# A change to a kernel

A Trainium2 kernel in Tile for eight cores. Each change is traced through the code before it is run; then its result is given, and at the end why.

## The inputs

From the reference program:

~~~python
kernel_name = 'mk_prb_d1_jaxref_r4_4f3c0f'
~~~

The reference program's inputs, by name, type and shape, before any split over the cores:

~~~text
L0_attn_x: bfloat16 [8, 1024, 256]
L0_attn_Wq: bfloat16 [256, 256]
L0_attn_Wk: bfloat16 [256, 256]
L0_attn_Wv: bfloat16 [256, 256]
L0_attn_Eq: bfloat16 [129, 16]
L0_attn_Ek: bfloat16 [129, 16]
L0_attn_Ev: bfloat16 [129, 16]
L0_ffn_w_router: bfloat16 [256, 8]
L0_ffn_wi: bfloat16 [8, 256, 1024]
L0_ffn_wo: bfloat16 [8, 1024, 256]
~~~

## The kernel

This version passes the check below.

~~~python
import concourse.bass as bass
from concourse import mybir
BF = mybir.dt.bfloat16
F32 = mybir.dt.float32
I32 = mybir.dt.int32
U32 = mybir.dt.uint32
ALU = mybir.AluOpType
ACTF = mybir.ActivationFunctionType
AX = mybir.AxisListType
RW = 32 * 192 + 64
def input_shard_spec():
    return {"L0_attn_x": (("core_a", "core_b", "hbm"), None, None)}
def kernel(tc, ins, outs):
    from contextlib import ExitStack
    nc = tc.nc
    V, S, G, PE = nc.vector, nc.scalar, nc.gpsimd, nc.tensor
    x_d = ins["L0_attn_x"]
    out = outs[0]
    load = [0.0, 0.0]
    def mm(o, lhsT, rhs, start=True, stop=True, par=1):
        n = 1
        for d in rhs.shape[1:]:
            n *= d
        k, m = lhsT.shape[0], 1
        for d in lhsT.shape[1:]:
            m *= d
        load[0] += n * k * m / 16384
        load[1] += max(n * 0.513 / par, 28.5)
        return PE.matmul(o, lhsT=lhsT, rhs=rhs, start=start, stop=stop, skip_group_check=True)
    scr0 = nc.dram_tensor("scr0", [256, 16], BF, kind="Internal")
    scr1 = nc.dram_tensor("scr1", [256, 16], BF, kind="Internal")
    xbuf = nc.dram_tensor("xbuf", [1024, 256], BF, kind="Internal")
    ebuf = nc.dram_tensor("ebuf", [1024, 256], BF, kind="Internal")
    skw = {(g, s): nc.dram_tensor(f"skw{g}{s}", [128, RW], BF, kind="Internal") for g in range(4) for s in "qk"}
    es = ExitStack()
    with es:
        base = es.enter_context(tc.sbuf_pool(name="base", bufs=1))
        lgp = es.enter_context(tc.psum_pool(name="lgp", bufs=2))
        pop = es.enter_context(tc.psum_pool(name="pop", bufs=1))
        msp = es.enter_context(tc.psum_pool(name="msp", bufs=3))
        def bank(name="mb"):
            return msp.tile([128, 512], F32, name=name, tag="mb")
        mo = ExitStack()
        mpool = mo.enter_context(tc.sbuf_pool(name="mpool", bufs=1, side="right"))
        eo_ = ExitStack()
        early = eo_.enter_context(tc.sbuf_pool(name="early", bufs=1, side="right"))
        xt = base.tile([128, 8, 256], BF, name="xt")
        xv = x_d[0].rearrange("(t p) d -> p t d", p=128)
        for c in range(4):
            nc.sync.dma_start(out=xt[:, 2 * c:2 * c + 2, :], in_=xv[:, 2 * c:2 * c + 2, :])
        Er, Eb = {}, {}
        for nm in ("q", "k", "v"):
            d = ins["L0_attn_E" + nm]
            Er[nm] = early.tile([128, 16], BF, name="Er" + nm)
            nc.scalar.dma_start(out=Er[nm][:], in_=d[0:128, :])
            Eb[nm] = early.tile([128, 2, 16], BF, name="Eb" + nm)
            nc.scalar.dma_start(out=Eb[nm][:, 0, :], in_=d[0:1, :].partition_broadcast(128))
            nc.scalar.dma_start(out=Eb[nm][:, 1, :], in_=d[128:129, :].partition_broadcast(128))
        Er1q = early.tile([128, 16], BF, name="Er1q")
        nc.scalar.dma_start(out=Er1q[:], in_=ins["L0_attn_Eq"][1:129, :])
        Wraw = {}
        for nm in ("q", "k", "v"):
            Wraw[nm] = early.tile([128, 2, 256], BF, name="W" + nm)
            nc.sync.dma_start(out=Wraw[nm][:], in_=ins["L0_attn_W" + nm][:, :].rearrange("(k p) e -> p k e", p=128))
        wr = early.tile([128, 2, 8], BF, name="wr")
        nc.sync.dma_start(out=wr[:], in_=ins["L0_ffn_w_router"][:, :].rearrange("(k p) e -> p k e", p=128))
        ident = base.tile([128, 128], BF, name="ident")
        identL = base.tile([128, 128], BF, name="identL")
        identR = base.tile([128, 128], BF, name="identR")
        ones = base.tile([128, 128], BF, name="ones")
        triu = base.tile([128, 128], BF, name="triu")
        anti = base.tile([128, 128], BF, name="anti")
        iota_e = base.tile([128, 8], F32, name="iota_e")
        mneg = {s: base.tile([128, 128], BF, name="mneg" + s) for s in "qk"}
        zero = base.tile([128, 128], BF, name="zero")
        V.memset(ones[:], 1.0)
        V.memset(zero[:], 0.0)
        G.affine_select(out=ident[:], in_=ones[:], pattern=[[-1, 128]], compare_op=ALU.is_equal, fill=0.0,
                        base=0, channel_multiplier=1)
        G.affine_select(out=anti[:], in_=ones[:], pattern=[[1, 128]], compare_op=ALU.is_equal, fill=0.0,
                        base=-127, channel_multiplier=1)
        G.memset(mneg["q"][:], -1.0)
        G.memset(mneg["k"][:], -1.0)
        G.affine_select(out=mneg["q"][:], in_=mneg["q"][:], pattern=[[1, 128]], compare_op=ALU.is_ge, fill=0.0,
                        base=-127, channel_multiplier=1)
        G.affine_select(out=mneg["k"][0:64], in_=mneg["k"][0:64], pattern=[[1, 128]], compare_op=ALU.is_ge, fill=0.0,
                        base=-63, channel_multiplier=1)
        G.affine_select(out=mneg["k"][64:128], in_=mneg["k"][64:128], pattern=[[1, 128]], compare_op=ALU.is_ge,
                        fill=0.0, base=-127, channel_multiplier=1)
        G.affine_select(out=triu[:], in_=ones[:], pattern=[[1, 128]], compare_op=ALU.is_ge, fill=0.0,
                        base=0, channel_multiplier=-1)
        G.iota(iota_e[:], pattern=[[128, 8]], base=0, channel_multiplier=0, allow_small_or_imprecise_dtypes=True)
        V.memset(identL[:], 0.0)
        V.memset(identR[:], 0.0)
        V.tensor_copy(identL[0:64, 0:64], ident[0:64, 0:64])
        V.tensor_copy(identR[64:128, 64:128], ident[64:128, 64:128])
        pidx = base.tile([128, 1], I32, name="pidx")
        pmod = base.tile([128, 1], I32, name="pmod")
        rowc = base.tile([128, 2], F32, name="rowc")
        G.iota(pidx[:], pattern=[[0, 1]], base=0, channel_multiplier=1)
        V.tensor_single_scalar(pmod[:], pidx[:], 31, op=ALU.bitwise_and)
        V.tensor_scalar(rowc[:, 0:1], pmod[:], 17.0, None, op0=ALU.is_equal)
        V.tensor_scalar(rowc[:, 1:2], pmod[:], 16.0, None, op0=ALU.is_equal)
        A = {nm: base.tile([128, 4, 1024], BF, name="A" + nm) for nm in ("q0", "q1", "k0", "k1")}
        Vt = [base.tile([128, 8, 288], BF, name=f"V{i}") for i in range(2)]
        EVT = base.tile([128, 256, 16], BF, name="EVT")
        EVC = base.tile([128, 64, 2, 16], BF, name="EVC")
        OT = base.tile([128, 4, 1024], BF, name="OT")
        OTp = base.tile([128, 4, 1024], BF, name="OTp")
        TK = base.tile([128, 128], BF, name="TK")
        TQ = base.tile([128, 128], BF, name="TQ")
        NB = 2
        bqs = [base.tile([128, 4, 832], BF, name=f"bq{i}") for i in range(NB)]
        bks = [base.tile([128, 4, 832], BF, name=f"bk{i}") for i in range(NB)]
        for b in bks:
            V.memset(b[64:128, :, 0:64], 0.0)
            V.memset(b[0:64, :, 768:832], 0.0)
        pp_ = es.enter_context(tc.sbuf_pool(name="pp_", bufs=3))
        pw_ = es.enter_context(tc.sbuf_pool(name="pw_", bufs=1))
        PW = [{"d": pw_.tile([128, 128, 4, 4, 4], BF, name="PWd"), "c": pw_.tile([128, 64, 4, 4, 4], BF, name="PWc")}, None]
        G.memset(PW[0]["c"][64:128, :, 0], 0.0)
        RVTs = [pw_.tile([128, 64, 16], BF, name=f"RVT{i}") for i in range(2)]
        st_ = ExitStack()
        stp = st_.enter_context(tc.sbuf_pool(name="stp", bufs=1))
        stgs = [stp.tile([128, 64 + 16 * 192], BF, name=f"stg{i}") for i in range(3)]
        for s_ in stgs:
            V.memset(s_[:, 0:64], 0.0)
            V.memset(s_[:, 64:].rearrange("p (n c) -> p n c", c=192)[:, :, 128:192], 0.0)
        for i in range(2):
            V.memset(Vt[i][:, :, 0:272].rearrange("p t (h d) -> p t h d", d=17)[:, :, :, 16:17], 1.0)
            V.memset(Vt[i][:, :, 272:288], 0.0)
        st = early.tile([128, 8, 6], F32, name="st")
        mv = early.tile([128, 8, 2], F32, name="mv")
        rstd = early.tile([128, 8], F32, name="rstd")
        nmr = early.tile([128, 8], F32, name="nmr")
        epst = early.tile([128, 1], F32, name="epst")
        V.memset(epst[:], 1e-5)
        for t in range(8):
            V.bn_stats(st[:, t, :], xt[:, t, :])
            V.bn_aggr(mv[:, t, :], st[:, t, :])
        S.activation(rstd[:], mv[:, :, 1], ACTF.Ln, bias=epst[:])
        S.activation(rstd[:], rstd[:], ACTF.Exp, scale=-0.5)
        V.scalar_tensor_tensor(nmr[:], mv[:, :, 0], -1.0, rstd[:], op0=ALU.mult, op1=ALU.mult)
        xh = mpool.tile([128, 8, 256], BF, name="xh")
        xhT = early.tile([128, 2, 1024], BF, name="xhT")
        xlT = early.tile([128, 2, 1024], BF, name="xlT")
        Wp = {}
        for nm in ("q", "k"):
            Wp[nm] = early.tile([128, 2, 16, 32], BF, name="Wp" + nm)
            G.memset(Wp[nm][:], 0.0)
            for k in range(2):
                G.tensor_copy(Wp[nm][:, k, :, 0:16], Wraw[nm][:, k, :].rearrange("p (h d) -> p h d", d=16))
        Dd = {}
        for nm in ("q", "k", "v"):
            Dd[nm] = early.tile([128, 2, 16], BF, name="D" + nm)
            for i in range(2):
                V.tensor_tensor(Dd[nm][:, i, :], Er[nm][:], Eb[nm][:, i, :], op=ALU.subtract)
        Dq1 = early.tile([128, 16], BF, name="Dq1")
        V.tensor_tensor(Dq1[:], Er1q[:], Eb["q"][:, 0, :], op=ALU.subtract)
        ppt = early.tile([128, 2, 16], F32, name="ppt")
        pdf = early.tile([128, 2, 16], F32, name="pdf")
        ppr = early.tile([128, 2], F32, name="ppr")
        V.tensor_tensor(ppt[:, 0, :], Dd["q"][:, 0, :], Dd["k"][:, 0, :], op=ALU.mult)
        for a, nm in enumerate("qk"):
            V.tensor_tensor(pdf[:, a, :], Eb[nm][:, 1, :], Eb[nm][:, 0, :], op=ALU.subtract)
        V.tensor_tensor(ppt[:, 1, :], pdf[:, 0, :], pdf[:, 1, :], op=ALU.mult)
        V.reduce_sum(ppr[:], ppt[:], axis=AX.X)
        V.tensor_tensor(ppr[:, 0:1], ppr[:, 0:1], ppr[:, 1:2], op=ALU.subtract)
        Ds = early.tile([128, 2, 4, 32], BF, name="Ds")
        V.memset(Ds[:], 0.0)
        V.tensor_copy(Ds[:, 0, :, 0:16], Dd["k"][:, 1:2, :].to_broadcast([128, 4, 16]))
        V.tensor_copy(Ds[:, 1, :, 0:16], Dq1[:].unsqueeze(1).to_broadcast([128, 4, 16]))
        V.tensor_copy(Ds[:, 0, :, 17:18], ppr[:, 0:1].unsqueeze(1).to_broadcast([128, 4, 1]))
        for n, (tab, mov) in enumerate(((TK, anti), (TQ, ident))):
            tp = bank("tp")
            mm(tp[:, 0:128], Ds[:, n, :, :], mov[:])
            V.tensor_copy(tab[:], tp[:, 0:128])
        bvec = base.tile([128, 4], F32, name="bvec")
        bp = bank("bp")
        for a, nm in enumerate(("q", "k")):
            ebs = early.tile([128, 2, 4, 32], BF, name="Ebs" + nm)
            V.memset(ebs[:], 0.0)
            for i in range(2):
                V.tensor_copy(ebs[:, i, :, 0:16], Eb[nm][:, i:i + 1, :].to_broadcast([128, 4, 16]))
                mm(bp[:, 2 * a + i:2 * a + i + 1], ebs[0:1, i, :, :], ones[0:1, 0:1])
        for i in range(2):
            V.tensor_tensor(bvec[:, i:i + 1], bp[:, i:i + 1], rowc[:, 0:1], op=ALU.add)
            V.tensor_tensor(bvec[:, 2 + i:3 + i], bp[:, 2 + i:3 + i], rowc[:, 1:2], op=ALU.subtract)
        for t in range(8):
            V.tensor_scalar(xh[:, t, :], xt[:, t, :], mv[:, t, 0:1], rstd[:, t:t + 1], op0=ALU.subtract, op1=ALU.mult)
        ev = 0
        for hf in range(2):
            for k in range(2):
                tp = bank("tp")
                for tt in range(4):
                    t = hf * 4 + tt
                    mm(tp[:, tt * 128:(tt + 1) * 128], xh[:, t, k * 128:(k + 1) * 128], ident[:])
                (S.copy if k else V.tensor_copy)(xhT[:, k, hf * 512:(hf + 1) * 512], tp[:])
        def proj(g):
            for a, nm in enumerate(("k", "q")):
                b0 = 2 if nm == "k" else 0
                for hf in range(2):
                    pj = bank("pj")
                    for k in range(2):
                        mm(pj[:], Wp[nm][:, k, 4 * g:4 * g + 4, :], xhT[:, k, hf * 512:(hf + 1) * 512], k == 0, k == 1)
                    for i in range(2):
                        dst = A[nm + str(i)][:, g, hf * 512:(hf + 1) * 512]
                        bv = bvec[:, b0 + i:b0 + i + 1]
                        if i == 0:
                            S.activation(dst, pj[:], ACTF.Identity, bias=bv)
                        else:
                            V.tensor_scalar(dst, pj[:], bv, None, op0=ALU.add)
        for g in range(4):
            proj(g)
        for t in range(8):
            pj = bank("pj")
            for k in range(2):
                mm(pj[:, 0:256], xhT[:, k, t * 128:(t + 1) * 128], Wraw["v"][:, k, :], k == 0, k == 1)
            for i in range(2):
                V.tensor_tensor(Vt[i][:, t, 0:272].rearrange("p (h d) -> p h d", d=17)[:, :, 0:16],
                                pj[:, 0:256].rearrange("p (h d) -> p h d", d=16),
                                Eb["v"][:, i:i + 1, :].to_broadcast([128, 16, 16]), op=ALU.add)
        def ev_tables():
            zt = early.tile([128, 16], BF, name="zt")
            V.memset(zt[:], 0.0)
            nc.sync.dma_start(out=scr0[0:128, :], in_=zt[:])
            nc.sync.dma_start(out=scr0[128:256, :], in_=Dd["v"][:, 0, :])
            nc.sync.dma_start(out=scr1[0:128, :], in_=Dd["v"][:, 1, :])
            nc.sync.dma_start(out=scr1[128:256, :], in_=zt[:])
            G.memset(EVC[:], 0.0)
            for i, sc in enumerate((scr0[:, :], scr1[:, :])):
                er = early.tile([128, 128, 16], BF, name="er")
                nc.sync.dma_start(out=er[:], in_=bass.AP(tensor=sc.tensor, offset=sc.offset + 16,
                                                         ap=[[16, 128], [16, 128], [1, 16]]))
                for c4 in range(4):
                    tp = bank("tp")
                    mm(tp[:], anti[:], er[:, c4 * 32:c4 * 32 + 32, :])
                    S.copy(EVT[:, i * 128 + c4 * 32:i * 128 + c4 * 32 + 32, :],
                           tp[:].rearrange("p (c d) -> p c d", d=16))
            G.tensor_copy(EVC[64:128, :, 0, :], EVT[64:128, 192:256, :])
            G.tensor_copy(EVC[0:64, :, 1, :], EVT[0:64, 0:64, :])
        idx = mpool.tile([128, 2, 8], U32, name="idx")
        pk = mpool.tile([128, 2, 8], F32, name="pk")
        zx = mpool.tile([128, 256], BF, name="zx")
        V.memset(zx[:], 0.0)
        nc.sync.dma_start(out=xbuf[:, :].rearrange("(p n) d -> p n d", n=8), in_=zx[:].unsqueeze(1).to_broadcast([128, 8, 256]))
        def router():
            for t2 in range(4):
                tp = bank("tp")
                for tt in range(2):
                    t = t2 * 2 + tt
                    xf = early.tile([128, 256], F32, name="xf", bufs=2)
                    xl = early.tile([128, 256], BF, name="xl", bufs=2)
                    G.tensor_scalar(xf[:], xt[:, t, :], mv[:, t, 0:1], rstd[:, t:t + 1],
                                    op0=ALU.subtract, op1=ALU.mult)
                    G.tensor_tensor(xl[:], xf[:], xh[:, t, :], op=ALU.subtract)
                    for k in range(2):
                        mm(tp[:, k * 256 + tt * 128:k * 256 + (tt + 1) * 128], xl[:, k * 128:(k + 1) * 128], ident[:])
                yield
                V.tensor_copy(xlT[:, :, t2 * 256:(t2 + 1) * 256], tp[:].rearrange("p (k l) -> p k l", k=2))
            yield
            lgs = early.tile([128, 8, 8], F32, name="lgs")
            m8 = early.tile([128, 8, 8], F32, name="m8")
            rp = bank("rp")
            for t in range(8):
                for n, (src, k) in enumerate(((xhT, 0), (xhT, 1), (xlT, 0), (xlT, 1))):
                    mm(rp[:, t * 8:t * 8 + 8], src[:, k, t * 128:(t + 1) * 128], wr[:, k, :], n == 0, n == 3)
            V.tensor_copy(lgs[:], rp[:, 0:64].rearrange("p (t e) -> p t e", e=8))
            for t in range(8):
                V.max(m8[:, t, :], lgs[:, t, :])
            mk = early.tile([128, 2, 8, 8], BF, name="mk")
            for kk in range(2):
                V.tensor_tensor(mk[:, kk], lgs[:], m8[:, :, kk:kk + 1].to_broadcast([128, 8, 8]), op=ALU.is_equal)
            pr = early.tile([128, 8, 8], F32, name="pr")
            ssum = early.tile([128, 8], F32, name="ssum")
            V.tensor_tensor(pr[:], lgs[:], m8[:, :, 0:1].to_broadcast([128, 8, 8]), op=ALU.subtract)
            S.activation(pr[:], pr[:], ACTF.Exp)
            V.reduce_sum(ssum[:], pr[:], axis=AX.X)
            V.reciprocal(ssum[:], ssum[:])
            V.tensor_tensor(pr[:], pr[:], ssum[:].unsqueeze(2).to_broadcast([128, 8, 8]), op=ALU.mult)
            yield
            yield
            cp = bank("cp")
            mkf = mk[:].rearrange("p k t e -> p (k t) e")
            mm(cp[:, 0:128], triu[:], mk[:].rearrange("p k t e -> p (k t e)"), True, False)
            for s in range(15):
                mm(cp[:, (s + 1) * 8:128], ones[:], mkf[:, s:s + 1, :].to_broadcast([128, 15 - s, 8]), False, s == 14)
            cm = early.tile([128, 3, 2, 8, 8], F32, name="cm")
            rd = early.tile([128, 3, 2, 8], F32, name="rd")
            V.tensor_tensor(cm[:, 0], cp[:, 0:128].rearrange("p (k t e) -> p k t e", k=2, t=8), mk[:], op=ALU.mult)
            for kk in range(2):
                V.tensor_tensor(cm[:, 1, kk], mk[:, kk], iota_e[:].unsqueeze(1).to_broadcast([128, 8, 8]), op=ALU.mult)
                V.tensor_tensor(cm[:, 2, kk], mk[:, kk], pr[:], op=ALU.mult)
            V.reduce_sum(rd[:].rearrange("p a k t -> p (a k t)"), cm[:].rearrange("p a k t e -> p (a k t) e"), axis=AX.X)
            V.tensor_copy(pk[:], rd[:, 2])
            ovf = early.tile([128, 2, 8], F32, name="ovf")
            V.tensor_scalar(ovf[:], rd[:, 0], 128.5, 4096.0, op0=ALU.is_gt, op1=ALU.mult)
            V.scalar_tensor_tensor(ovf[:], rd[:, 0], -1.0, ovf[:], op0=ALU.add, op1=ALU.add)
            V.tensor_tensor(idx[:], ovf[:], rd[:, 1], op=ALU.add)
            sent = []
            for kk in range(2):
                for t in range(8):
                    d = G.indirect_dma_start(out=xbuf[:, :], out_offset=bass.IndirectOffsetOnAxis(ap=idx[:, kk, t:t + 1], axis=0),
                                             in_=xh[:, t, :], in_offset=None, bounds_check=1023, oob_is_err=False)
                    for p in sent:
                        tc.declare_no_dep(d.ins, p, reason="every token copy has a slot of its own")
                    sent.append(d.ins)
        wts = {}
        def load_wi(e):
            w = wpool.tile([128, 2, 1024], BF, name="wi")
            nc.sync.dma_start(out=w[:], in_=ins["L0_ffn_wi"][e].rearrange("(k p) f -> p k f", p=128))
            wts["i", e] = w
        def load_wo(e):
            w = wpool.tile([128, 8, 256], BF, name="wo")
            nc.sync.dma_start(out=w[:], in_=ins["L0_ffn_wo"][e].rearrange("(k p) f -> p k f", p=128))
            wts["o", e] = w
        def moe():
            hst = mpool2.tile([128, 4, 8, 128], BF, name="hst")
            gth = mpool2.tile([128, 8, 2, 256], BF, name="gth")
            G.memset(gth[:], 0.0)
            load_wi(0)
            for eb in range(2):
                for e in range(4 * eb, 4 * eb + 4):
                    if e % 4 < 3:
                        load_wi(e + 1)
                    xs = wpool.tile([128, 256], BF, name="xs")
                    nc.sync.dma_start(out=xs[:], in_=xbuf[e * 128:(e + 1) * 128, :])
                    gp = bank("gp")
                    for k in range(2):
                        mm(gp[:, k * 128:(k + 1) * 128], xs[:, k * 128:(k + 1) * 128], ident[:])
                    ein = wpool.tile([128, 2, 128], BF, name="ein")
                    V.tensor_copy(ein[:], gp[:, 0:256].rearrange("p (k c) -> p k c", k=2))
                    yield
                    wi = wts["i", e]
                    for hf in range(2):
                        hp = bank("hp")
                        for ff in range(4):
                            f = hf * 4 + ff
                            for k in range(2):
                                mm(hp[:, ff * 128:(ff + 1) * 128], wi[:, k, f * 128:(f + 1) * 128], ein[:, k, :],
                                   k == 0, k == 1)
                        V.tensor_copy(hst[:, e % 4, hf * 4:hf * 4 + 4, :], hp[:].rearrange("p (f c) -> p f c", f=4))
                        yield
                load_wo(4 * eb)
                for e2 in range(4):
                    S.activation(hst[:, e2], hst[:, e2], ACTF.Gelu_apprx_tanh)
                if eb == 0:
                    load_wi(4)
                for e in range(4 * eb, 4 * eb + 4):
                    if e % 4 < 3:
                        load_wo(e + 1)
                    ep = bank("ep")
                    for f in range(8):
                        mm(ep[:, 0:256], hst[:, e % 4, f, :], wts["o", e][:, f, :], f == 0, f == 7)
                    eo = wpool.tile([128, 256], BF, name="eo")
                    V.tensor_copy(eo[:], ep[:, 0:256])
                    nc.sync.dma_start(out=ebuf[e * 128:(e + 1) * 128, :], in_=eo[:])
                    yield
            for t in range(8):
                for kk in range(2):
                    G.indirect_dma_start(out=gth[:, t, kk, :], out_offset=None, in_=ebuf[:, :],
                                         in_offset=bass.IndirectOffsetOnAxis(ap=idx[:, kk, t:t + 1], axis=0),
                                         bounds_check=1023, oob_is_err=False)
            for t in range(8):
                tm = wpool.tile([128, 256], F32, name="tm")
                V.scalar_tensor_tensor(tm[:], gth[:, t, 0, :], pk[:, 0, t:t + 1], xt[:, t, :], op0=ALU.mult, op1=ALU.add)
                V.scalar_tensor_tensor(xt[:, t, :], gth[:, t, 1, :], pk[:, 1, t:t + 1], tm[:], op0=ALU.mult, op1=ALU.add)
            yield
        stn = [0]
        def tables(g):
            if True:
                for s in "qk":
                    src = A["k0"] if s == "q" else A["q0"]
                    tab = TQ if s == "q" else TK
                    for jp in range(2):
                        stg = stgs[stn[0] % 3]
                        stn[0] += 1
                        for th in range(2):
                            kb = [bank("kb") for _ in range(2)]
                            for tt in range(4):
                                T = th * 4 + tt
                                for jj in range(2):
                                    rows = slice(32 * (2 * jp + jj), 32 * (2 * jp + jj) + 32)
                                    mm(kb[jj][:, tt * 128:(tt + 1) * 128], src[rows, g, 128 * T:128 * T + 128], tab[rows, :], par=2)
                            for jj in range(2):
                                for tt in range(4):
                                    n = 64 + (jj * 8 + th * 4 + tt) * 192
                                    c = 127
                                    V.scalar_tensor_tensor(stg[:, n:n + 128], mneg[s][:],
                                                           kb[jj][:, tt * 128 + c:tt * 128 + c + 1],
                                                           kb[jj][:, tt * 128:tt * 128 + 128], op0=ALU.mult, op1=ALU.add)
                            yield
                        d = skw[g, s]
                        if jp == 0:
                            nc.sync.dma_start(out=d[:, 0:64 + 16 * 192], in_=stg[:])
                        else:
                            nc.sync.dma_start(out=d[:, 64 + 16 * 192:RW], in_=stg[:, 64:])
        def skew(d, p0, j0, nj, T0, nT, d0, n):
            a = d[:, :]
            off = a.offset + p0 * (RW - 1) + 63 + (j0 * 8 + T0) * 192 + d0
            return bass.AP(tensor=a.tensor, offset=off, ap=[[RW - 1, 64], [8 * 192, nj], [192, nT], [1, n]])
        bsel = {}
        def load_b(hf, g):
            i = (hf * 4 + g) % NB
            bsel[hf, g] = (bqs[i], bks[i])
            for s, b in (("q", bqs[i]), ("k", bks[i])):
                d = skw[g, s]
                for h in range(2):
                    ps = slice(64 * h, 64 * h + 64)
                    nc.sync.dma_start(out=b[ps, :, 64 * h:64 * h + 768].rearrange("p j (t c) -> p j t c", c=192),
                                      in_=skew(d, 64 * h, 0, 4, 4 * hf, 4, 64 * h, 192))
                if s == "q" and hf == 0:
                    nc.sync.dma_start(out=b[0:64, :, 768:832], in_=skew(d, 0, 0, 4, 4, 1, 0, 64)[:, :, 0])
                if s == "q" and hf == 1:
                    nc.sync.dma_start(out=b[64:128, :, 0:64], in_=skew(d, 64, 0, 4, 3, 1, 192, 64)[:, :, 0])
        def step(g, hf, T, po, first, last):
            lo = hf * 512
            dl = 128 * T
            Tl = T - 4 * hf
            P = pp_.tile([128, 4, 512], BF, name="P")
            bd = min(max(dl + 64, lo), lo + 512)
            pieces = [(i, a, b) for i, a, b in ((0, lo, bd), (1, bd, lo + 512)) if b > a]
            diag = 0 <= Tl < 4
            left = T > 0 and 1 <= Tl <= 4
            right = T < 7 and -1 <= Tl <= 2
            if diag or left or right:
                bq, bk = bsel[hf, g]
            for pair in range(2):
                lg = lgp.tile([128, 2, 512], F32, name="lg", tag="lg")
                js = [(jj, pair * 2 + jj) for jj in range(2)]
                for jj, j in js:
                    rows = slice(32 * j, 32 * j + 32)
                    for n, (i, a, b) in enumerate(pieces):
                        mm(lg[:, jj, a - lo:b - lo], A[f"k{i}"][rows, g, dl:dl + 128], A[f"q{i}"][rows, g, a:b], n == 0, False, 2)
                for jj, j in js:
                    if diag:
                        o = lg[:, jj, dl - lo:dl - lo + 128]
                        mm(o, ident[:], bq[:, j, 192 * Tl + 64:192 * Tl + 192], False, False)
                        mm(o, bk[:, j, 192 * Tl + 64:192 * Tl + 192], ident[:], False, True)
                    if left:
                        mm(lg[:, jj, dl - 64 - lo:dl - lo], identL[:], bq[:, j, 192 * Tl:192 * Tl + 64], False, False)
                    if right:
                        mm(lg[:, jj, dl + 128 - lo:dl + 192 - lo], identR[:], bq[:, j, 192 * Tl + 192:192 * Tl + 256], False, False)
                for jj, j in js:
                    if left:
                        mm(lg[0:64, jj, dl - 64 - lo:dl - lo], bk[:, j, 192 * Tl:192 * Tl + 64], ident[:, 64:128], False, True)
                    if right:
                        mm(lg[64:128, jj, dl + 128 - lo:dl + 192 - lo], bk[:, j, 192 * Tl + 192:192 * Tl + 256],
                           ident[:, 0:64], False, True)
                S.activation(P[:, pair * 2:pair * 2 + 2, :], lg[:], ACTF.Exp, scale=0.25)
            if diag:
                G.tensor_copy(PW[hf]["d"][:, :, Tl, g, :], P[:, :, dl - lo:dl - lo + 128].rearrange("p j l -> p l j"))
            if left:
                with tc.high_priority():
                    V.tensor_copy(PW[hf]["c"][0:64, :, Tl - 1, g, :], P[0:64, :, dl - 64 - lo:dl - lo].rearrange("p j l -> p l j"))
            if right:
                with tc.high_priority():
                    V.tensor_copy(PW[hf]["c"][64:128, :, Tl + 1, g, :], P[64:128, :, dl + 128 - lo:dl + 192 - lo].rearrange("p j l -> p l j"))
            def pv():
                for j in range(4):
                    h = 4 * g + j
                    for pi, (i, a, b) in enumerate(pieces):
                        mm(po[32 * j:32 * j + 32, a - lo:b - lo], Vt[i][:, T, h * 17:h * 17 + 32],
                           P[:, j, a - lo:b - lo], first and pi == 0, last and not warm[0], 4)
                keep(po, last)
            return pv
        pend = []
        warm = [False]
        def keep(po, last):
            n = 0
            if warm[0]:
                t = load[1] + 220
                while load[0] + 512 * n < 1.1 * max(1850, t + 263 * n) and n < 8:
                    n += 1
                n = max(n, 1 if last else 0)
                for i in range(n):
                    mm(po[:], zero[:], A["q0"][:, 0, 0:512], False, last and i == n - 1)
            load[0] = load[1] = 0.0
        def flush():
            while pend:
                pend.pop(0)()
        def run(hf, g, Ts, partial):
            po = pop.tile([128, 512], F32, name="po")
            lo = hf * 512
            for n, T in enumerate(Ts):
                pv = step(g, hf, T, po, n == 0, n == len(Ts) - 1)
                flush()
                pend.append(pv)
                yield
            def evac():
                with tc.high_priority():
                    if partial:
                        V.tensor_copy(OTp[:, g, lo:lo + 512], po[:])
                    else:
                        V.tensor_tensor(OT[:, g, lo:lo + 512], po[:], OTp[:, g, lo:lo + 512], op=ALU.add)
            pend.append(evac)
        def rel_v(hf):
            RV = OTp[0:64, :, 0:512]
            RVT = RVTs[hf]
            pd = PW[hf]["d"][:].rearrange("p l t g j -> p l (t g j)")
            pc = PW[hf]["c"][:].rearrange("p l t g j -> p l (t g j)")
            for b in range(4):
                rb = bank("rb")
                rv4 = rb[0:64, :].rearrange("p (h i d) -> p h i d", h=2, i=16)
                yield
                for i in range(16):
                    mm(rv4[:, :, i, :], pc[:, b * 16 + i, :], EVC[:, b * 16 + i, :, :], i == 0, False)
                for h in range(2):
                    yield
                    for i in range(16):
                        pl = h * 64 + b * 16 + i
                        mm(rv4[:, h, i, :], pd[:, pl, :], EVT[:, 64 + pl, :], False, h == 1 and i == 15)
                for h in range(2):
                    V.tensor_copy(RV.rearrange("p g (e h b i) -> p h b i g e", h=2, b=4, i=16)[:, h, b],
                                  rv4[:, h].rearrange("p i (g e) -> p i g e", e=4))
                yield
            for dh in range(2):
                tb = bank("tb")
                for d8 in range(8):
                    mm(tb[:, d8 * 64:(d8 + 1) * 64], RV[:, (dh * 8 + d8) // 4, (d8 % 4) * 128:(d8 % 4) * 128 + 128], ident[0:64, 0:64])
                V.tensor_copy(RVT[:, :, dh * 8:dh * 8 + 8], tb[:].rearrange("p (d x) -> p x d", d=8))
                yield
        def finalize(hf, mine, fin):
            RVT = RVTs[hf]
            for tl in range(4):
                t = hf * 4 + tl
                tp = bank("tp")
                for g in range(4):
                    mm(tp[:, g * 128:(g + 1) * 128], OT[:, g, t * 128:(t + 1) * 128], ident[:])
                tv = tp[:].rearrange("p (h d) -> p h d", d=32)
                rc = fin.tile([128, 16, 1], F32, name="rc", bufs=2)
                nm_ = fin.tile([128, 16, 16], F32, name="nm_", bufs=2)
                V.reciprocal(rc[:], tv[:, :, 16:17])
                V.tensor_tensor(nm_[:], tv[:, :, 0:16], RVT[:, tl * 16:(tl + 1) * 16, :], op=ALU.add)
                V.tensor_tensor(nm_[:], nm_[:], rc[:].to_broadcast([128, 16, 16]), op=ALU.mult)
                V.tensor_tensor(mine[:, tl, :], nm_[:].rearrange("p h d -> p (h d)"), xt[:, t, :], op=ALU.add)
                yield
        def send(hf, mine, every):
            with tc.collective(replica_groups=[list(range(8))], shared_outs=[every[:]], sems=1) as cc:
                (recv,) = cc.sems
                cc.remote_dma_broadcast_einops(every[:].rearrange("p r t d -> p r (t d)"),
                                               mine[:].rearrange("p t d -> p (t d)"),
                                               remote_sem=recv, repeat="R p f -> S p R f")
                cc.wait_inc(recv, 16, acquire=[every[:]])
            for r in range(8):
                (nc.sync if r % 2 == 0 else nc.scalar).dma_start(
                    out=out[r, hf * 512:(hf + 1) * 512].rearrange("(t p) d -> p t d", p=128), in_=every[:, r])
        def chain(*gens):
            for gen in gens:
                yield from gen
        def advance(gen, n):
            for _ in range(n):
                if next(gen, "end") == "end":
                    return False
            return True
        ev_tables()
        def drain(gen):
            while advance(gen, 1):
                pass
        def A_(hf, g, partial=True):
            return run(hf, g, (5, 6, 7) if hf == 0 else (0, 1, 2), partial)
        def B_(hf, g, partial=False):
            return run(hf, g, (4, 3, 2, 1, 0) if hf == 0 else (3, 4, 5, 6, 7), partial)
        def kick(n):
            kk = bank("kk")
            for _ in range(n):
                mm(kk[:], ident[:], A["q0"][:, 0, 0:512])
        def fill(main, *gens):
            for _ in main:
                for f in gens:
                    advance(f, 1)
        es.enter_context(tc.manual_schedule(engines={mybir.EngineType.PE}))
        tabs = [tables(g) for g in range(4)]
        tg = chain(*tabs)
        rt = router()
        advance(tg, 2)
        fill(A_(0, 0), tg)
        fill(chain(A_(0, 1), A_(0, 2)), tg, rt)
        load_b(0, 0)
        fill(chain(A_(0, 3), A_(1, 0), A_(1, 1)), tg, rt)
        drain(rt)
        load_b(0, 1)
        eo_.close()
        mpool2 = mo.enter_context(tc.sbuf_pool(name="mpool2", bufs=1, side="right", reuse_waits="tile"))
        wpool = mo.enter_context(tc.sbuf_pool(name="wpool", bufs=2, side="right", reuse_waits="tile"))
        mg = moe()
        warm[0] = True
        kick(10)
        fill(B_(0, 0), tg)
        drain(tabs[2])
        load_b(0, 2)
        fill(B_(0, 1), tg, mg)
        drain(tg)
        load_b(0, 3)
        st_.close()
        pw2 = es.enter_context(tc.sbuf_pool(name="pw2", bufs=1, reuse_waits="tile"))
        PW[1] = {"d": pw2.tile([128, 128, 4, 4, 4], BF, name="PWd1"), "c": pw2.tile([128, 64, 4, 4, 4], BF, name="PWc1")}
        G.memset(PW[1]["c"][0:64, :, 3], 0.0)
        fill(B_(0, 2), mg)
        load_b(1, 0)
        fill(B_(0, 3), mg)
        load_b(1, 1)
        rv0 = rel_v(0)
        rv1 = rel_v(1)
        b = B_(1, 0)
        advance(b, 1)
        fill(b, rv0, mg)
        load_b(1, 2)
        fill(B_(1, 1), rv0, mg)
        load_b(1, 3)
        fill(B_(1, 2, True), rv0, mg)
        drain(rv0)
        drain(mg)
        mo.close()
        fin2 = es.enter_context(tc.sbuf_pool(name="fin2", bufs=1, side="right"))
        mines = [fin2.tile([128, 4, 256], BF, name=f"mine{h}") for h in range(2)]
        everys = [fin2.tile([128, 8, 4, 256], BF, name=f"every{h}") for h in range(2)]
        f0 = finalize(0, mines[0], fin2)
        b = B_(1, 3, True)
        advance(b, 1)
        fill(b, f0)
        drain(f0)
        send(0, mines[0], everys[0])
        fill(chain(A_(1, 2, False), A_(1, 3, False)), rv1, rv1, rv1)
        drain(rv1)
        flush()
        drain(finalize(1, mines[1], fin2))
        send(1, mines[1], everys[1])
~~~

## The check

Each version is built for the chip and then run in the instruction-level simulator with its race detector on. The run must end, and the outputs must be finite and agree with the reference within bounds. A version can fail by a data race, a semaphore race, a deadlock, NaN or inf, wrong values, a read of memory that it has not written, or a refusal by the build. The simulator fills memory that was never written with NaN and refuses most reads of bytes that still belong to an earlier tile. Tile gives a tile its slot at its first write; tiles of one tag take their slots in the order in which the code first writes them, while other ready work may be reordered; a deadlock over slots is found when the kernel is built. The race detector takes semaphore waits and drains, with what follows from them, as order. Queue order serves between TensorE's matmuls and transposes, except in the row-tile case below; on another engine it does not order a compute instruction's write after an earlier compute instruction's read, whatever the distance. It also counts as data races, when nothing orders them, two engines on one PSUM bank and 32-partition quadrant, reads included; two matmuls from different row tiles of one tiling mode into one bank and quadrant; and two Pool instructions in which different Q7 cores both read or both write the same 16 partitions, the cores being counted from each operand's start partition. A wait on an engine's compute instruction covers its earlier compute instructions. Most reads of SBUF or PSUM bytes last written under another tensor's name are refused, padding included.

## Change 1, to the kernel above

~~~diff
--- before.py
+++ after.py
@@ -35,10 +35,16 @@
     es = ExitStack()
     with es:
         base = es.enter_context(tc.sbuf_pool(name="base", bufs=1))
-        lgp = es.enter_context(tc.psum_pool(name="lgp", bufs=2))
+        lgp = es.enter_context(tc.psum_pool(name="lgp", bufs=3))
         pop = es.enter_context(tc.psum_pool(name="pop", bufs=1))
-        msp = es.enter_context(tc.psum_pool(name="msp", bufs=3))
+        msp = es.enter_context(tc.psum_pool(name="msp", bufs=1))
+        early_banks = [0]
         def bank(name="mb"):
+            if early_banks is not None and early_banks and early_banks[0] % 4 < 3:
+                early_banks[0] += 1
+                return lgp.tile([128, 2, 512], F32, name=name, tag="lg")[:, 0, :]
+            if early_banks:
+                early_banks[0] += 1
             return msp.tile([128, 512], F32, name=name, tag="mb")
         mo = ExitStack()
         mpool = mo.enter_context(tc.sbuf_pool(name="mpool", bufs=1, side="right"))
@@ -228,15 +234,21 @@
             nc.sync.dma_start(out=scr1[0:128, :], in_=Dd["v"][:, 1, :])
             nc.sync.dma_start(out=scr1[128:256, :], in_=zt[:])
             G.memset(EVC[:], 0.0)
+            ers = [early.tile([128, 128, 16], BF, name=f"er{i}") for i in range(2)]
             for i, sc in enumerate((scr0[:, :], scr1[:, :])):
-                er = early.tile([128, 128, 16], BF, name="er")
+                er = ers[i]
                 nc.sync.dma_start(out=er[:], in_=bass.AP(tensor=sc.tensor, offset=sc.offset + 16,
                                                          ap=[[16, 128], [16, 128], [1, 16]]))
+            yield
+            for i in range(2):
+                er = ers[i]
                 for c4 in range(4):
+                    yield
                     tp = bank("tp")
                     mm(tp[:], anti[:], er[:, c4 * 32:c4 * 32 + 32, :])
                     S.copy(EVT[:, i * 128 + c4 * 32:i * 128 + c4 * 32 + 32, :],
                            tp[:].rearrange("p (c d) -> p c d", d=16))
+            yield
             G.tensor_copy(EVC[64:128, :, 0, :], EVT[64:128, 192:256, :])
             G.tensor_copy(EVC[0:64, :, 1, :], EVT[0:64, 0:64, :])
         idx = mpool.tile([128, 2, 8], U32, name="idx")
@@ -375,21 +387,19 @@
                     for jp in range(2):
                         stg = stgs[stn[0] % 3]
                         stn[0] += 1
-                        for th in range(2):
-                            kb = [bank("kb") for _ in range(2)]
-                            for tt in range(4):
-                                T = th * 4 + tt
-                                for jj in range(2):
-                                    rows = slice(32 * (2 * jp + jj), 32 * (2 * jp + jj) + 32)
-                                    mm(kb[jj][:, tt * 128:(tt + 1) * 128], src[rows, g, 128 * T:128 * T + 128], tab[rows, :], par=2)
-                            for jj in range(2):
+                        for jj in range(2):
+                            rows = slice(32 * (2 * jp + jj), 32 * (2 * jp + jj) + 32)
+                            for th in range(2):
+                                kb = bank("kb")
+                                for tt in range(4):
+                                    T = th * 4 + tt
+                                    mm(kb[:, tt * 128:(tt + 1) * 128], src[rows, g, 128 * T:128 * T + 128], tab[rows, :])
                                 for tt in range(4):
                                     n = 64 + (jj * 8 + th * 4 + tt) * 192
-                                    c = 127
                                     V.scalar_tensor_tensor(stg[:, n:n + 128], mneg[s][:],
-                                                           kb[jj][:, tt * 128 + c:tt * 128 + c + 1],
-                                                           kb[jj][:, tt * 128:tt * 128 + 128], op0=ALU.mult, op1=ALU.add)
-                            yield
+                                                           kb[:, tt * 128 + 127:tt * 128 + 128],
+                                                           kb[:, tt * 128:tt * 128 + 128], op0=ALU.mult, op1=ALU.add)
+                                yield
                         d = skw[g, s]
                         if jp == 0:
                             nc.sync.dma_start(out=d[:, 0:64 + 16 * 192], in_=stg[:])
@@ -425,14 +435,15 @@
             right = T < 7 and -1 <= Tl <= 2
             if diag or left or right:
                 bq, bk = bsel[hf, g]
-            for pair in range(2):
-                lg = lgp.tile([128, 2, 512], F32, name="lg", tag="lg")
-                js = [(jj, pair * 2 + jj) for jj in range(2)]
-                for jj, j in js:
+            lgs = [lgp.tile([128, 2, 512], F32, name="lg", tag="lg") for _ in range(2)]
+            for n, (i, a, b) in enumerate(pieces):
+                for j in range(4):
                     rows = slice(32 * j, 32 * j + 32)
-                    for n, (i, a, b) in enumerate(pieces):
-                        mm(lg[:, jj, a - lo:b - lo], A[f"k{i}"][rows, g, dl:dl + 128], A[f"q{i}"][rows, g, a:b], n == 0, False, 2)
-                for jj, j in js:
+                    mm(lgs[j // 2][:, j % 2, a - lo:b - lo], A[f"k{i}"][rows, g, dl:dl + 128], A[f"q{i}"][rows, g, a:b],
+                       n == 0, False, 4)
+            def full(pair):
+                for jj in range(2):
+                    j, lg = pair * 2 + jj, lgs[pair]
                     if diag:
                         o = lg[:, jj, dl - lo:dl - lo + 128]
                         mm(o, ident[:], bq[:, j, 192 * Tl + 64:192 * Tl + 192], False, False)
@@ -441,13 +452,20 @@
                         mm(lg[:, jj, dl - 64 - lo:dl - lo], identL[:], bq[:, j, 192 * Tl:192 * Tl + 64], False, False)
                     if right:
                         mm(lg[:, jj, dl + 128 - lo:dl + 192 - lo], identR[:], bq[:, j, 192 * Tl + 192:192 * Tl + 256], False, False)
-                for jj, j in js:
+            def half(pair):
+                for jj in range(2):
+                    j, lg = pair * 2 + jj, lgs[pair]
                     if left:
                         mm(lg[0:64, jj, dl - 64 - lo:dl - lo], bk[:, j, 192 * Tl:192 * Tl + 64], ident[:, 64:128], False, True)
                     if right:
                         mm(lg[64:128, jj, dl + 128 - lo:dl + 192 - lo], bk[:, j, 192 * Tl + 192:192 * Tl + 256],
                            ident[:, 0:64], False, True)
-                S.activation(P[:, pair * 2:pair * 2 + 2, :], lg[:], ACTF.Exp, scale=0.25)
+            full(0)
+            half(0)
+            S.activation(P[:, 0:2, :], lgs[0][:], ACTF.Exp, scale=0.25)
+            half(1)
+            full(1)
+            S.activation(P[:, 2:4, :], lgs[1][:], ACTF.Exp, scale=0.25)
             if diag:
                 G.tensor_copy(PW[hf]["d"][:, :, Tl, g, :], P[:, :, dl - lo:dl - lo + 128].rearrange("p j l -> p l j"))
             if left:
@@ -553,7 +571,7 @@
                 if next(gen, "end") == "end":
                     return False
             return True
-        ev_tables()
+        early_banks.clear()
         def drain(gen):
             while advance(gen, 1):
                 pass
@@ -573,23 +591,27 @@
         tabs = [tables(g) for g in range(4)]
         tg = chain(*tabs)
         rt = router()
-        advance(tg, 2)
-        fill(A_(0, 0), tg)
-        fill(chain(A_(0, 1), A_(0, 2)), tg, rt)
+        et = ev_tables()
+        advance(et, 1)
+        advance(tg, 1)
+        fill(A_(0, 0), tg, tg)
+        fill(A_(0, 1), tg, tg, rt)
+        fill(chain(A_(0, 2), A_(0, 3)), tg, tg, rt)
         load_b(0, 0)
-        fill(chain(A_(0, 3), A_(1, 0), A_(1, 1)), tg, rt)
+        fill(chain(A_(1, 0), A_(1, 1)), tg, tg, rt, et)
         drain(rt)
+        drain(et)
         load_b(0, 1)
         eo_.close()
         mpool2 = mo.enter_context(tc.sbuf_pool(name="mpool2", bufs=1, side="right", reuse_waits="tile"))
         wpool = mo.enter_context(tc.sbuf_pool(name="wpool", bufs=2, side="right", reuse_waits="tile"))
         mg = moe()
         warm[0] = True
-        kick(10)
-        fill(B_(0, 0), tg)
+        kick(8)
+        fill(B_(0, 0), tg, tg)
         drain(tabs[2])
         load_b(0, 2)
-        fill(B_(0, 1), tg, mg)
+        fill(B_(0, 1), tg, tg)
         drain(tg)
         load_b(0, 3)
         st_.close()
~~~

### Trace

1. Hunks in order.
 - Pools: `lgp` goes from 2 to 3 slots of two banks and `msp` from 3 slots to 1. `bank()` borrows a `lg` slot while `early_banks` is non-empty.
 - `ev_tables` becomes a generator with two tiles `er0`, `er1`.
 - `tables` uses one `kb` per (jj, th) and yields after each.
 - `step` makes both `lg` tiles first, then runs `full`/`half`, with pair 1 in the order half, full.
 - `ev_tables()` is replaced by `early_banks.clear()`.
 - The driver is re-timed: `tg` advances twice per step, `et` joins, `kick(8)` replaces `kick(10)`, and `mg` leaves the `B_(0, 1)` fill.

2. PSUM size. `lgp` takes 3 x 2 = 6 banks, `pop` 1 and `msp` 1, which makes 8. The PSUM page gives 8 banks per partition, so the pools fit exactly.

3. `bank()` before the clear. Counts 0, 1, 2 take `lgp`, count 3 takes `msp`, and so on. The result `[:, 0, :]` is a [128, 512] view, and users slice it as `tp[:, 0:128]` or `pj[:]`, both of which stay inside one bank. Each early user writes and reads its bank with no generator break in between. After `early_banks.clear()` the list is empty and false, so both `if` lines are skipped and every later bank is the single `msp` slot.

4. SBUF for the second `er` (128 x 16 x 2 = 4096 bytes).
 - Base is about 104352, `pp_` 12288, `pw_` 28672, `stp` 18816, `mpool` 4736.
 - `early` with both `er` tiles is about 32256.
 - The sum is about 201120 bytes, against about 208 KiB.
 The slack is over 11 KiB. The later phases, with `mpool2`, `wpool` and `pw2`, gain no tile.

5. Do `EVT` and `EVC` get written before they are read? Their only readers are in `rel_v`. `et` is advanced once, then in the fill of `A_(1, 0), A_(1, 1)`, and `drain(et)` stands before `eo_.close()`. Both `er` loads follow the four writes to `scr0` and `scr1` in code, with tracked dependencies. The writers precede the readers.

6. `tables`: row tiles and counts. One `kb` now receives four matmuls of the same 32 rows, so one row tile per bank. The next `kb`, perhaps with other rows, takes the slot only after the V readers release it. The `stg` index `64 + (jj * 8 + th * 4 + tt) * 192` covers n = 64 to 64 + 15*192 as before. Each g yields 16 times. Before `load_b(0, 0)` the advances number 1 + 6 + 6 + 12 = 25, past the 17 that end group 0. Before `load_b(0, 1)` they number 37, past 33. `drain(tabs[2])` and `drain(tg)` cover groups 2 and 3. No skew table is read early.

7. `step`: do four row tiles share a bank? `lgs[j // 2][:, j % 2, ...]` gives j = 0..3 four separate banks. The first piece uses start = True on 128 output partitions, which clears the bank's written bits in all four quadrants. The second piece, with start = False, overwrites its clear columns. Every `full` and `half` matmul adds with start = False, so putting `half(1)` before `full(1)` changes only the summation order. Those matmuls come after the start matmuls on TensorE, where matmuls complete in program order. For T = 5, hf = 0 there is one piece and neither function emits anything.

8. Three `lg` slots against two per step. Step n takes slots a and b, and step n+1 takes c and then a. Slot a is freed by the first Exp, whose inputs are all earlier on TensorE. The pv matmuls read P and the flush comes after the next step, so no lg tile waits on later PE work. No cycle arises here.

9. The single `msp` slot and generators that yield while holding it. The router does `mm(tp...)`, `yield`, `V.tensor_copy(xlT..., tp[:]...)`, while `tg` writes a `kb` in between. The copy needs only matmuls already issued. It sits on VectorE, outside the `manual_schedule` set, so it may run ahead of the blocked `kb` readers. The slot comes free and this case does not lock. `rp`, `cp`, `gp`, `hp`, `ep` and the `et` banks are each written and read within one segment.

10. `rel_v` is different. It does `rb = bank("rb")`, `yield`, 16 `pc` matmuls, `yield`, 16 matmuls for h = 0, `yield`, 16 for h = 1, and only then the `V.tensor_copy(RV...)` reads. From its first write to its last, `rb` spans two yields, and the writes are TensorE instructions. Does another generator write a bank there? `fill(b, rv0, mg)` alternates `rv0` and `mg`.

11. Count `mg`. It has 16 segments per `eb` (12 for gp/hp, 4 for ep). `fill(B_(0, 2), mg)` runs 5 and `fill(B_(0, 3), mg)` runs 5, so 10 are done.
 - In `B_(1, 0)`, after `advance(b, 1)`, the first trip runs rv segment 1 (no write) and mg segment 11 (e = 3, hf = 0), which opens and closes an `hp`.
 - The second trip runs rv segment 2, which first writes `rb` and takes the only slot. mg segment 12 (e = 3, hf = 1) then does `hp = bank("hp")` and its first matmul.
 - The third trip holds the h = 0 matmuls into `rb`, and the fourth the h = 1 matmuls and the copies.

12. Can that `hp` matmul obtain a slot? The slot frees only after the `rb` copies, which need the h = 0 and h = 1 matmuls. Those stand after the `hp` matmul in code, and `tc.manual_schedule(engines={mybir.EngineType.PE})` keeps TensorE in written order. So the `hp` matmul waits for matmuls queued behind it on its own engine. With three slots `rb` could hold one while `hp` and `ep` cycled through the rest; one slot leaves none. Python's ordering makes this certain, not schedule-dependent.

13. Remaining places. `finalize(0)` runs after `drain(rv0)` and alone. The three `rv1` entries are one generator, so only one `rb` is open at a time. `kick(8)` finishes its bank with no reader. `send` is unchanged. None adds another fault.

14. Weighing. The arithmetic, flags, tables and space hold as traced. The `rb`/`hp` cycle over the single `mb` slot appears on every schedule and is met when slots are assigned, before any value is computed. The forecast is a deadlock reported by the build.

Verdict before the run: it deadlocks (chance of passing: 4 in 100).

### Result

The version deadlocked.

~~~text
concourse.bass_interp.DeadlockException: Deadlock detected!
Tile wo_2764 (needed by I-2765, InstDMACopy from kernel.py::327) is waiting for a slot of tag 'wo' (without tag= or offset=, a tile's tag is its name) of pool 'wpool' (bufs=2); all of that tag's slots are held by wo_2685, wo_2693.
Tile wi_2954 (needed by I-2955, InstDMACopy from kernel.py::323) is waiting for a slot of tag 'wi' (without tag= or offset=, a tile's tag is its name) of pool 'wpool' (bufs=2); all of that tag's slots are held by wi_2296, wi_2691.
Tile xs_3336 (needed by I-3337, InstDMACopy from kernel.py::339) is waiting for a slot of tag 'xs' (without tag= or offset=, a tile's tag is its name) of pool 'wpool' (bufs=2); all of that tag's slots are held by xs_2956, xs_3141.
Tile hp_2611 (needed by I-2612, InstMatmult from kernel.py::29) is waiting for a slot of tag 'mb' of pool 'msp' (bufs=1); all of that tag's slots are held by rb_2536.
If the tiles on a line above must be live at the same time, raise bufs= for their tag or give some of them another tag.
Core 0, ins I-2613, InstMatmult from kernel.py::29 deadlocked waiting for instruction I-2612, InstMatmult from kernel.py::29 to start in instruction I-2613
Core 0, ins I-2614, InstMatmult from kernel.py::29 deadlocked waiting for instruction I-2613, InstMatmult from kernel.py::29 to start in instruction I-2614
Core 0, ins I-2618, InstMatmult from kernel.py::29 deadlocked waiting for instruction I-2615, InstMatmult from concourse/kernels/
~~~

## Trying a fix

Steps 10 to 12 hold: `hp_2611`, needed by matmul I-2612, waits for the one `mb` slot, held by `rb_2536`; the `wi`, `wo` and `xs` lines follow. `msp` at `bufs=1` set it off. `rb` can be filled and copied within one segment, which keeps the PSUM split.

~~~diff
--- before.py
+++ after.py
@@ -525,5 +525,4 @@
                     mm(rv4[:, :, i, :], pc[:, b * 16 + i, :], EVC[:, b * 16 + i, :, :], i == 0, False)
                 for h in range(2):
-                    yield
                     for i in range(16):
                         pl = h * 64 + b * 16 + i
~~~

Every write to `rb` and both copies now stand between two yields, so no `hp`, `gp` or `ep` matmul comes between them. `rel_v` falls to ten working segments; `drain(rv0)` and `drain(rv1)` still precede both `finalize` calls. Matmul order inside `rb` is unchanged. The router's `tp` still spans a yield, but its copy waits for no later matmul. The main risk is a race or wrong value in the reordered `step` that the deadlock hid. Chance of passing: 82 in 100.

The patched version passed the check.

The run confirms that nothing behind the deadlock fails the check; the patched version was not run on a chip. The patch cures the fault, giving up only the two yields per `rb`: the one before the h = 0 matmuls and the one before the h = 1 matmuls. "ten working segments" is wrong: ten segments, six emitting instructions. "still precede both `finalize` calls" fits `drain(rv0)` only; `drain(rv1)` follows `finalize(0)`. The router's `tp` still spans a yield and could be closed likewise.

## Why change 1 failed

A generator that keeps the only slot of a tag across a yield lets another generator put a TensorE write of that tag before the matmuls which release it. `manual_schedule` keeps TensorE in written order, so that write can never get a slot. The rule comes from the code and the message. Before the change `msp` had three slots, so `rb` could keep one while the tiles of `moe` cycled through the others.

On a chip. The build stops while the instructions are being ordered, so no program exists and nothing reaches a chip.

The trace in hindsight. The forecast was right. Steps 10 to 12 decided it, and recounted, these hold.

One side remark is false. Step 5 says of `EVT` and `EVC` that "Their only readers are in `rel_v`", yet the two `G.tensor_copy(EVC...)` calls in `ev_tables` read `EVT`; they follow its `S.copy` writes, so nothing breaks.

Step 9's finding that the router does not lock holds: the patched version passed with the router's yield in place. Step 4's sum recounts to 201120. The patched version keeps the tables and the new `step` order and passed, with values inside the bounds. No second fault showed.

To carry over. When a pool shared by interleaved generators loses slots, list each tile whose TensorE writes cross a yield, and check whether another generator writes a tile of that tag there with no slot left, while TensorE is kept in written order.
